# A change to a kernel

A Trainium2 kernel in Tile for eight cores. Each change is traced through the code before it is run; then its result is given, and at the end why.

## The inputs

From the reference program:

~~~python
kernel_name = 'mk_audio_tower_d1_tok_audfeat512_r4_32d3b5'
~~~

The reference program's inputs, by name, type and shape, before any split over the cores:

~~~text
x: bfloat16 [128, 256, 128]
L0_tok_W: bfloat16 [1, 128]
L0_tok_b: bfloat16 [1]
L0_attn_W_Q: bfloat16 [128, 128]
L0_attn_W_K: bfloat16 [128, 128]
L0_attn_W_V: bfloat16 [128, 128]
L0_attn_W_G: bfloat16 [128, 128]
L0_attn_W_O: bfloat16 [128, 128]
L0_attn_gn_weight: bfloat16 [128]
L0_attn_gn_bias: bfloat16 [128]
L0_ffn_Wg: bfloat16 [128, 8]
L0_ffn_W1: bfloat16 [8, 128, 512]
L0_ffn_b1: bfloat16 [8, 512]
L0_ffn_W2: bfloat16 [8, 512, 128]
L0_ffn_b2: bfloat16 [8, 128]
L0_ffn_ln_g: bfloat16 [128]
L0_ffn_ln_b: bfloat16 [128]
L0_ffn_out_g: bfloat16 [128]
L0_ffn_out_b: bfloat16 [128]
~~~

## The kernel

This version passes the check below.

~~~python
import heapq
import numpy as np
import ml_dtypes
from concourse import mybir
BF = mybir.dt.bfloat16
F32 = mybir.dt.float32
U32 = mybir.dt.uint32
I32 = mybir.dt.int32
ACT = mybir.ActivationFunctionType
OP = mybir.AluOpType
EPS = 1e-5
G = 2
NB = 16
NBG = NB // G
TG = 512 // G
TI = TG // 128
NBLK = 2 * NBG
PREP = 0.9
LEAD = 5
def input_shard_spec():
    return {"x": (("core_a", "core_b", "hbm"), None, None)}
class Plan:
    def __init__(self):
        self.free = {}
        self.now = 0.0
        self.lag = 0.0
        self.local = {}
        self.heap = []
        self.count = 0
    def op(self, eng, dur):
        nominal = self.local.get(eng, self.now)
        start = max(nominal, self.free.get(eng, 0.0))
        self.local[eng] = nominal + dur
        self.free[eng] = start + dur
        if eng != "P":
            self.lag = max(self.lag, start - nominal)
    def launch(self, t, gen, bias=0.0):
        heapq.heappush(self.heap, (t + bias, self.count, t, bias, gen))
        self.count += 1
    def run(self):
        while self.heap:
            _, k, t, bias, gen = heapq.heappop(self.heap)
            self.now, self.lag, self.local = t, 0.0, {}
            try:
                t = t + next(gen)
            except StopIteration:
                continue
            t += self.lag
            heapq.heappush(self.heap, (t + bias, k, t, bias, gen))
class Engine:
    def __init__(self, eng, key, plan):
        self.eng, self.key, self.plan = eng, key, plan
    def __getattr__(self, name):
        fn = getattr(self.eng, name)
        def call(*args, **kw):
            out = kw["out"] if "out" in kw else args[0]
            n = int(np.prod(out.shape[1:]))
            if self.key == "T":
                dur = 0.005 if "tile_position" in kw and out.shape[0] == 32 else 0.0007 * n + 0.01
            elif self.key == "S":
                dur = 0.055 + 0.00083 * n
            elif self.key == "V":
                dur = 0.066 + 0.00105 * n
            else:
                dur = 0.66 if kw.get("op") == OP.pow else 0.4
            self.plan.op(self.key, dur)
            return fn(*args, **kw)
        return call
def _consts():
    p = np.arange(128)
    ident = np.eye(128, dtype=np.float32)
    g16 = np.where((p[:, None] // 16) == np.arange(8)[None, :], 1.0 / 16, 0.0)
    gam = 1.0 - np.exp2(-5.0 - np.arange(8))
    t = np.arange(32)
    d = t[None, :] - t[:, None]
    decay = np.stack([np.where(d >= 0, np.exp(d * np.log(gm)), 0.0) * 0.25 for gm in gam], axis=1)
    decay = np.tile(decay.reshape(32, 256), (4, 1))
    dmask = np.zeros((128, NBLK), np.float32)
    rowoff = np.zeros((128, 1), np.float32)
    for i in range(NBLK):
        r = 32 * (i % 4) + i // 4
        dmask[r, i] = 1.0
        rowoff[r] = 128.0 * (i % 2)
    c1 = np.concatenate([ident, dmask, g16], axis=1).astype(ml_dtypes.bfloat16)
    bmask = ((p[:, None] // 32) % 2 == np.arange(2)[None, :]).astype(np.float32)
    iot = np.stack([2.0 * p, 2.0 * p + 1], axis=1)
    e8 = np.tile(np.arange(8)[None, :], (128, 1))
    cf = np.concatenate([iot, rowoff, np.full((128, 1), EPS), e8, np.full((128, 16), -0.5),
                         np.full((128, 4), 0.5), bmask], axis=1).astype(np.float32)
    return c1, cf, decay.astype(np.float32)
def kernel(tc, ins, outs):
    nc = tc.nc
    Y = nc.sync
    plan = Plan()
    V, S, P, T = nc.vector, nc.scalar, nc.gpsimd, nc.tensor
    x, out = ins["x"], outs[0]
    c1n, cfn, dcn = _consts()
    c1d = nc.inline_tensor(c1n, name="c1d")
    dcd = nc.inline_tensor(dcn, name="dcd")
    cfd = nc.inline_tensor(cfn, name="cfd")
    with tc.sbuf_pool(name="w", bufs=1) as wp, tc.sbuf_pool(name="s", bufs=1) as sp, \
            tc.psum_pool(name="ps", bufs=1) as pp:
        turn = [0, 0]
        def bank(k, shape, dt, name):
            return pp.tile(shape, dt, name=name, offset=2048 * k)
        def single(g, shape, dt, name):
            turn[g] += 1
            return bank(2 * g + turn[g] % 2, shape, dt, name)
        def double(k, shape, dt, name):
            return bank(4 + 2 * (k % 2), shape, dt, name)
        xs = wp.tile([128, NB, 2, 128], BF, name="xs")
        c1 = wp.tile([128, c1n.shape[1]], BF, name="c1")
        decay = wp.tile([128, 8, 32], F32, name="decay")
        cf = wp.tile([128, cfn.shape[1]], F32, name="cf")
        wz = wp.tile([128, 63], BF, name="wz")
        onesb = wp.tile([128, 128], BF, name="onesb")
        wkqg = wp.tile([128, 5, 128], BF, name="wkqg")
        wvi = wp.tile([128, 2, 128], BF, name="wvi")
        vz = [wp.tile([128, TI, 2, 4, 64], BF, name=f"vz{g}") for g in range(G)]
        onesrow = wp.tile([1, 512], BF, name="onesrow")
        o128 = wp.tile([1, 128], BF, name="o128")
        V.memset(onesb[:], 1.0)
        V.memset(wz[:], 0.0)
        V.memset(wkqg[:, 0:4, :], 0.0)
        for g in range(G):
            V.memset(vz[g][:], 0.0)
        V.memset(onesrow[:], 1.0)
        V.memset(o128[:], 1.0 / 128)
        vec = wp.tile([128, 4], BF, name="vec")
        col = lambda n: ins[n].rearrange("(d o) -> d o", o=1)
        wqkvg = wp.tile([128, 4, 128], BF, name="wqkvg")
        w1 = wp.tile([128, 8, 512], BF, name="w1")
        b1 = wp.tile([1, 4096], BF, name="b1")
        gnb = wp.tile([1, 128], BF, name="gnb")
        wg = wp.tile([128, 8], BF, name="wg")
        b2 = wp.tile([8, 128], BF, name="b2")
        wo0 = wp.tile([128, 128], BF, name="wo0")
        ogb = wp.tile([128, 2, 128], BF, name="ogb")
        w2 = wp.tile([128, 8, 4, 128], BF, name="w2")
        def load_x(q):
            Y.dma_start(out=xs[:, 4 * q:4 * q + 4, :, :].rearrange("p b r d -> p b (r d)"),
                        in_=x[4 * q:4 * q + 4].rearrange("b (p r) d -> p b (r d)", r=2))
        def load_w1(q):
            Y.dma_start(out=w1[:, 2 * q:2 * q + 2, :], in_=ins["L0_ffn_W1"][2 * q:2 * q + 2].rearrange("e d h -> d e h"))
        def load_w(eng, i):
            eng.dma_start(out=wqkvg[:, i, :], in_=ins["L0_attn_W_" + "KQVG"[i]][:, :])
        S.dma_start(out=c1[:], in_=c1d[:, :])
        load_x(0)
        load_x(1)
        S.dma_start(out=wz[:, 31:32], in_=ins["L0_tok_W"].rearrange("o d -> d o"))
        P.dma_start(out=vec[:, 0:1], in_=col("L0_ffn_ln_g"))
        load_w(Y, 2)
        S.dma_start(out=cf[:], in_=cfd[:, :])
        S.preload_act_table(ACT.Gelu_apprx_tanh)
        P.dma_start(out=vec[:, 1:2], in_=col("L0_ffn_ln_b"))
        load_w(Y, 1)
        load_w(P, 0)
        load_w1(0)
        P.dma_start(out=b1[:], in_=ins["L0_ffn_b1"].rearrange("(o e) h -> o (e h)", o=1))
        load_w1(1)
        load_w(P, 3)
        load_x(2)
        P.dma_start(out=vec[:, 2:3], in_=col("L0_attn_gn_weight"))
        load_x(3)
        P.dma_start(out=decay[:].rearrange("p h t -> p (h t)"), in_=dcd[:, :])
        Y.dma_start(out=wo0[:], in_=ins["L0_attn_W_O"][:, :])
        P.dma_start(out=gnb[:], in_=ins["L0_attn_gn_bias"].rearrange("(o d) -> o d", o=1))
        load_w1(2)
        load_w1(3)
        Y.dma_start(out=wg[:], in_=ins["L0_ffn_Wg"][:, :])
        Y.dma_start(out=b2[:], in_=ins["L0_ffn_b2"][:, :])
        Y.dma_start(out=ogb[:, 0, :], in_=ins["L0_ffn_out_g"].rearrange("(o d) -> o d", o=1).broadcast_to([128, 128]))
        Y.dma_start(out=ogb[:, 1, :], in_=ins["L0_ffn_out_b"].rearrange("(o d) -> o d", o=1).broadcast_to([128, 128]))
        for q in range(2):
            Y.dma_start(out=w2[:, 4 * q:4 * q + 4].rearrange("p e c d -> p e (c d)"),
                        in_=ins["L0_ffn_W2"][4 * q:4 * q + 4].rearrange("e (p c) d -> p e (c d)", c=4))
        identb, dmask, g16 = c1[:, 0:128], c1[:, 128:128 + NBLK], c1[:, 128 + NBLK:136 + NBLK]
        iot, rowoff, epsc, e8, mh, ph, bmask = (cf[:, 0:2], cf[:, 2:3], cf[:, 3:4], cf[:, 4:12], cf[:, 12:28], cf[:, 28:32],
                                                cf[:, 32:34])
        identf = wp.tile([128, 128], F32, name="identf")
        jcb = wp.tile([128, 128], BF, name="jcb")
        vecf = wp.tile([128, 4], F32, name="vecf")
        mm = wp.tile([128, 128], BF, name="mm")
        lnb128 = wp.tile([128, 1], F32, name="lnb128")
        wgf = wp.tile([128, 8], F32, name="wgf")
        wo = wp.tile([128, 128], BF, name="wo")
        w1p = wp.tile([128, 8, 512], BF, name="w1p")
        lng, lnb, gnw = (vecf[:, i:i + 1] for i in range(3))
        st = [dict() for _ in range(G)]
        def prep_a():
            V.tensor_scalar(out=jcb[:], in0=identb, scalar1=-1.0 / 128, scalar2=None, op0=OP.add)
            P.tensor_copy(out=wvi[:, 1, :], in_=identb)
            P.tensor_copy(out=identf[:], in_=identb)
            yield 2.4
            V.tensor_copy(out=vecf[:, 0:2], in_=vec[:, 0:2])
            V.tensor_scalar(out=lnb128[:], in0=lnb, scalar1=1.0 / 128, scalar2=None, op0=OP.mult)
            V.tensor_scalar(out=mm[:], in0=jcb[:], scalar1=lng, scalar2=lnb128[:], op0=OP.mult, op1=OP.add)
            yield 5.0
            P.tensor_copy(out=vecf[:, 2:3], in_=vec[:, 2:3])
            P.tensor_scalar(out=wo[:], in0=wo0[:], scalar1=0.5, scalar2=None, op0=OP.mult)
            yield 5.0
            P.tensor_copy(out=wgf[:], in_=wg[:])
        def centre():
            ps = bank(2, [128, 3, 128], F32, "wps")
            T.matmul(ps[:].rearrange("p a b -> p (a b)"), lhsT=jcb[:], rhs=wqkvg[:, 0:3].rearrange("p a b -> p (a b)"), start=True, stop=True)
            yield 0.6
            vs = wp.tile([128, 8], F32, name="vs")
            vc = wp.tile([128, 128], F32, name="vc")
            S.copy(out=vc[:], in_=ps[:, 2, :])
            yield 0.35
            V.tensor_reduce(out=vs[:], in_=vc[:].rearrange("p (h k) -> p h k", k=16), axis=mybir.AxisListType.X, op=OP.add)
            pr2 = lambda a: a.rearrange("p (g r k) -> p g r k", r=2, k=32)
            for r in range(2):
                S.copy(out=pr2(wkqg[:, 2 + r, :])[:, :, r, :], in_=pr2(ps[:, 1, :])[:, :, r, :])
            pr = lambda a: a.rearrange("p (h e k) -> p h e k", e=2, k=16)
            for e in range(2):
                S.copy(out=pr(wkqg[:, e, :])[:, :, e, :], in_=pr(ps[:, 0, :])[:, :, e, :])
            yield 0.35
            V.scalar_tensor_tensor(out=wvi[:, 0, :].rearrange("p (h k) -> p h k", k=16),
                                   in0=vs[:].unsqueeze(2).broadcast_to([128, 8, 16]), scalar=-1.0 / 16,
                                   in1=vc[:].rearrange("p (h k) -> p h k", k=16), op0=OP.mult, op1=OP.add)
        def warm(n):
            ps = bank(7, [128, 512], F32, "warm")
            for _ in range(n):
                T.matmul(ps[:].rearrange("p (a b) -> p a b", a=4), lhsT=onesb[:], rhs=onesb[:].unsqueeze(1).broadcast_to([128, 4, 128]), start=True, stop=True)
            yield 0.1
        def centre_gate():
            ps = bank(3, [128, 128], F32, "wpg")
            T.matmul(ps[:], lhsT=jcb[:], rhs=wqkvg[:, 3, :], start=True, stop=True)
            yield 0.4
            S.copy(out=wkqg[:, 4, :], in_=ps[:])
        def prep_w1(es, k):
            for e in es:
                ps = bank(k + e % 2, [128, 512], F32, "w1ps")
                T.matmul(ps[:], lhsT=mm[:], rhs=w1[:, e, :], start=True, stop=False)
                T.matmul(ps[:], lhsT=o128[:], rhs=b1[:, 512 * e:512 * e + 512], start=False, stop=True)
                yield PREP
                S.copy(out=w1p[:, e, :], in_=ps[:])
        def front(g):
            t, b0, s = str(g), g * NBG, st[g]
            sb = lambda shape, dt, name: sp.tile(shape, dt, name=name + t)
            xT = sb([128, NBG, 2, 128], BF, "xT")
            for q in range(2):
                dst = xT[:, 4 * q:4 * q + 4].rearrange("p b r t -> p (b r t)")
                tp = [bank((2 * q if g == 0 else (2, 6)[q]) + k, [128, 512], BF, "tp") for k in range(2)]
                for bl in range(4):
                    for r in range(2):
                        c = (bl % 2 * 2 + r) * 128
                        T.transpose(tp[bl // 2][:, c:c + 128], xs[:, b0 + 4 * q + bl, r, :], identb)
                if q == 0:
                    yield 1.0
                V.tensor_copy(out=dst[:, 0:512], in_=tp[0][:])
                S.copy(out=dst[:, 512:1024], in_=tp[1][:])
            yield 1.0
            sc = single(g, [128, 128], F32, "sc")
            for i in range(NBLK):
                bl, half = i // 2, i % 2
                j, k = i % 4, i // 4
                T.matmul(sc[32 * j:32 * j + 32, :].rearrange("p (t r) -> p r t", r=2), lhsT=wz[:, 31 - k:63 - k],
                         rhs=xT[:, bl, :, 64 * half:64 * half + 64],
                         start=(k == 0), stop=(k == NBLK // 4 - 1), tile_position=(0, 32 * j))
                if i == 7:
                    yield 0.8
            yield 0.5
            if g == 0:
                launch(0.0, prep_w1(range(0, 3), 6))
                launch(1.3, centre())
                launch(2.2, centre_gate())
            m = sb([128, 2, 8], F32, "m")
            idx = sb([128, 2, 8], U32, "idx")
            mr = sb([128, 128], F32, "mr")
            V.max(out=m[:, 0, :], in_=sc[:])
            yield 0.33
            V.match_replace(out=mr[:], in_to_replace=m[:, 0, :], in_values=sc[:], imm_value=-3.0e38)
            yield 0.2
            V.max_index(out=idx[:, 0, :], in_max=m[:, 0, :], in_values=sc[:])
            V.max(out=m[:, 1, :], in_=mr[:])
            yield 0.53
            V.max_index(out=idx[:, 1, :], in_max=m[:, 1, :], in_values=mr[:])
            yield 0.33
            ir = sb([128, NBLK, 16], BF, "ir")
            V.scalar_tensor_tensor(out=ir[:], in0=idx[:].rearrange("p a b -> p (a b)").unsqueeze(1).broadcast_to([128, NBLK, 16]),
                                   scalar=rowoff, in1=dmask.unsqueeze(2).broadcast_to([128, NBLK, 16]), op0=OP.add, op1=OP.mult)
            yield 0.55
            ib = single(g, [128, NBLK * 16], F32, "ib")
            T.matmul(ib[:], lhsT=onesb[:], rhs=ir[:].rearrange("p i j -> p (i j)"), start=True, stop=True)
            yield 0.4
            ibs = sb([128, NBLK * 16], BF, "ibs")
            S.copy(out=ibs[:], in_=ib[:])
            yield 0.42
            oh = sb([128, 2, NBG, 32], BF, "oh")
            for r in range(2):
                V.tensor_scalar(out=oh[:, r].rearrange("p b j -> p (b j)"), in0=ibs[:], scalar1=iot[:, r:r + 1], scalar2=None, op0=OP.is_equal)
            yield 0.55
            hp = single(g, [128, TG], F32, "hp")
            for b in range(NBG):
                for r in range(2):
                    T.matmul(hp[:, 32 * b:32 * b + 32], lhsT=xs[:, b0 + b, r, :], rhs=oh[:, r, b, :], start=(r == 0), stop=(r == 1))
            yield 0.65
            hT = sb([128, TG], BF, "hT")
            S.copy(out=hT[:], in_=hp[:])
            yield 0.45
            hv = []
            for i in range(TI):
                hv.append(single(g, [128, 2, 128], F32, f"hv{i}"))
                T.matmul(hv[i][:].rearrange("p a b -> p (a b)"), lhsT=hT[:, 128 * i:128 * i + 128],
                         rhs=wvi[:].rearrange("p a b -> p (a b)"), start=True, stop=True)
            kq = double(g, [128, 4, TG], F32, "kq")
            for i in (2, 3, 0, 1):
                T.matmul(kq[:, i, :], lhsT=wkqg[:, i, :], rhs=hT[:], start=True, stop=True)
            if g == 0:
                launch(0.0, prep_w1(range(3, 4), 6))
            yield 0.45
            s6 = sb([128, TI, 6], F32, "s6a")
            mv = sb([128, TI, 2], F32, "mva")
            for i in range(TI):
                V.bn_stats(out=s6[:, i, :], in_=hv[i][:, 1, :])
            yield 0.4
            for i in range(TI):
                V.bn_aggr(out=mv[:, i, :], in_=s6[:, i, :])
            kE = sb([128, 2, TG], BF, "kE")
            qT = sb([128, 2, TG], BF, "qT")
            S.copy(out=qT[:], in_=kq[:, 2:4, :])
            S.copy(out=kE[:], in_=kq[:, 0:2, :])
            yield 0.3
            ve = sb([128, TI], F32, "ve")
            r2 = sb([128, TI], F32, "r2")
            rs = sb([128, TI], F32, "rs")
            er = sb([128, TI], F32, "er")
            r2m = sb([128, TI, 2], F32, "r2m")
            V.tensor_scalar(out=ve[:], in0=mv[:, :, 1], scalar1=EPS, scalar2=None, op0=OP.add)
            yield 0.2
            P.tensor_tensor(out=rs[:], in0=ve[:], in1=mh[:, 0:TI], op=OP.pow)
            P.tensor_scalar(out=er[:], in0=ve[:], scalar1=EPS, scalar2=None, op0=OP.mult)
            V.reciprocal(out=r2[:], in_=ve[:])
            yield 0.2
            V.tensor_tensor(out=r2m[:], in0=r2[:].unsqueeze(2).broadcast_to([128, TI, 2]), in1=bmask.unsqueeze(1).broadcast_to([128, TI, 2]), op=OP.mult)
            yield 0.2
            for i in range(TI):
                src = hv[i][:, 0, :].rearrange("p (h e k) -> p h e k", e=2, k=16)
                dst = [vz[g][:, i, r].rearrange("p h (x k) -> p h x k", k=16)[:, :, ::3, :] for r in range(2)]
                for r in range(2):
                    if i == 0:
                        V.tensor_scalar(out=dst[r], in0=src, scalar1=r2m[:, i, r:r + 1], scalar2=None, op0=OP.mult)
                    else:
                        S.activation(out=dst[r], in_=src, func=ACT.Copy, scale=r2m[:, i, r:r + 1])
            pm = sb([128, 2, TI, 2, 2, 32], BF, "pm")
            s_ = double(g, [128, 2, 512], F32, "s_")
            for i in range(TI):
                for r in range(2):
                    for e in range(2):
                        for bl in range(4):
                            for gg in range(2):
                                b, c = 4 * i + bl, 32 * (4 * i + 2 * r + e)
                                T.matmul(s_[32 * bl:32 * bl + 32, gg, c:c + 32], lhsT=kE[64 * gg:64 * gg + 64, e, 32 * b:32 * b + 32],
                                         rhs=qT[64 * gg:64 * gg + 64, r, 32 * b:32 * b + 32], start=True, stop=True,
                                         tile_position=(64 * gg, 32 * bl))
            yield 0.6
            for i in range(TI):
                V.tensor_tensor(out=pm[:, :, i].rearrange("p g r e t -> p g (r e t)"), in0=s_[:, :, 128 * i:128 * i + 128],
                                in1=decay[:].rearrange("p (g h) t -> p g (h t)", g=2), op=OP.mult)
            xa = sb([128, TI, 128], BF, "xa")
            for i in range(TI):
                S.activation(out=xa[:, i, :], in_=hv[i][:, 1, :], func=ACT.Copy, scale=rs[:, i:i + 1])
            yield 0.85
            rp = double(g, [128, 2, 512], F32, "rp")
            for i in range(TI):
                for bp in range(2):
                    for e in range(2):
                        for hp_ in range(4):
                            for g2 in range(2):
                                c = 32 * (2 * i + bp)
                                T.matmul(rp[32 * hp_:32 * hp_ + 32, g2, c:c + 32], lhsT=vz[g][64 * g2:64 * g2 + 64, i, bp, hp_, 32 * e:32 * e + 32],
                                         rhs=pm[64 * g2:64 * g2 + 64, hp_ // 2, i, hp_ % 2, e, :], start=(e == 0), stop=(e == 1),
                                         tile_position=(64 * g2, 32 * hp_))
            R = single(g, [128, TG], BF, "R")
            for i in range(TI):
                T.transpose(R[:, 128 * i:128 * i + 128], xa[:, i, :], identb)
            yield 0.55
            rpv = rp[:, :, 0:128].rearrange("p g (i x) -> p i g x", i=TI)
            shp = lambda a: a.rearrange("p (i g x) -> p i g x", i=TI, g=2)
            sq = sb([128, TG], BF, "sq")
            S.activation(out=shp(sq[:]), in_=rpv, func=ACT.Square)
            yield 0.45
            rgb = single(g, [128, 512], F32, "rgb")
            vr = rgb[:, TG:TG + TI * 8].rearrange("p (i h) -> p i h", i=TI)
            for i in range(TI):
                T.matmul(vr[:, i, :], lhsT=sq[:, 128 * i:128 * i + 128], rhs=g16, start=True, stop=True)
            xaT = sb([128, TG], BF, "xaT")
            S.copy(out=xaT[:], in_=R[:])
            yield 0.35
            vre = sb([128, TI, 8], F32, "vre")
            rgt = sb([128, TI, 8], F32, "rgt")
            ta = sb([128, TI, 8], F32, "ta")
            rc = sb([128, TG], F32, "rc")
            V.tensor_tensor(out=vre[:], in0=vr, in1=er[:].unsqueeze(2).broadcast_to([128, TI, 8]), op=OP.add)
            yield 0.2
            V.tensor_scalar(out=rgt[:].bitcast(I32), in0=vre[:].bitcast(I32), scalar1=-0.5, scalar2=1597463007.0, op0=OP.mult, op1=OP.add)
            gp = single(g, [128, TG], F32, "gp")
            T.matmul(gp[:], lhsT=wkqg[:, 4, :], rhs=xaT[:], start=True, stop=False)
            T.matmul(gp[:], lhsT=gnb[:], rhs=onesrow[:, :TG], start=False, stop=False)
            yield 0.2
            if g == 0:
                launch(0.0, prep_w1(range(4, 5), 6))
            for k in range(2):
                V.tensor_tensor(out=ta[:], in0=rgt[:], in1=rgt[:], op=OP.mult)
                yield 0.21
                V.scalar_tensor_tensor(out=ta[:], in0=ta[:], scalar=-0.5, in1=vre[:], op0=OP.mult, op1=OP.mult)
                yield 0.21
                V.scalar_tensor_tensor(out=rgt[:], in0=ta[:], scalar=1.5, in1=rgt[:], op0=OP.add, op1=OP.mult)
                yield 0.21
            rgx = sb([128, TI, 8, 16], BF, "rgx")
            V.tensor_copy(out=rgx[:], in_=rgt[:].unsqueeze(3).broadcast_to([128, TI, 8, 16]))
            V.tensor_scalar(out=shp(rc[:]), in0=rpv, scalar1=gnw, scalar2=None, op0=OP.mult)
            yield 0.35
            for i in range(TI):
                T.matmul(rgb[:, 128 * i:128 * i + 128], lhsT=rgx[:, i].rearrange("p h k -> p (h k)"), rhs=identb, start=True, stop=True)
            yield 0.4
            nrm = sb([128, TG], BF, "nrm")
            V.tensor_tensor(out=nrm[:], in0=rgb[:, 0:TG], in1=rc[:], op=OP.mult)
            s["free"] = True
            yield 0.5
            T.matmul(gp[:], lhsT=identb, rhs=nrm[:], start=False, stop=True)
            yield 0.4
            th = sb([128, TG], F32, "th")
            S.activation(out=th[:], in_=gp[:], func=ACT.Tanh, scale=0.5)
            yield 0.42
            sil = sb([128, TG], BF, "sil")
            V.scalar_tensor_tensor(out=sil[:], in0=th[:], scalar=1.0, in1=gp[:], op0=OP.add, op1=OP.mult)
            h2 = single(g, [128, TI, 128], F32, "h2")
            yield 0.5
            for i in range(TI):
                T.matmul(h2[:, i, :], lhsT=sil[:, i::TI], rhs=wo[:], start=True, stop=False)
                T.matmul(h2[:, i, :], lhsT=hT[:, i::TI], rhs=identb, start=False, stop=True)
            if g == 0:
                launch(0.0, prep_w1(range(5, 8), 4))
            yield 0.6
            s6 = sb([128, TI, 6], F32, "s6b")
            mv2 = sb([128, TI, 2], F32, "mvb")
            for i in range(TI):
                V.bn_stats(out=s6[:, i, :], in_=h2[:, i, :])
            yield 0.4
            for i in range(TI):
                V.bn_aggr(out=mv2[:, i, :], in_=s6[:, i, :])
            yield 0.3
            v2 = sb([128, TI], F32, "v2")
            rz = sb([128, TI], F32, "rz")
            q = sb([128, TI], F32, "q")
            rho = sb([128, TI], F32, "rho")
            V.tensor_scalar(out=v2[:], in0=mv2[:, :, 1], scalar1=1.0 + EPS, scalar2=EPS * EPS, op0=OP.mult, op1=OP.add)
            yield 0.2
            P.tensor_tensor(out=rz[:], in0=v2[:], in1=mh[:, 0:TI], op=OP.pow)
            V.tensor_scalar(out=q[:], in0=mv2[:, :, 1], scalar1=EPS, scalar2=None, op0=OP.add)
            h2b = sb([128, TI, 128], F32, "h2b")
            V.tensor_tensor(out=h2b[:], in0=h2[:], in1=ogb[:, 1, :].unsqueeze(1).broadcast_to([128, TI, 128]), op=OP.add)
            V.reciprocal(out=q[:], in_=q[:])
            yield 0.9
            z = sb([128, TI, 128], F32, "z")
            zp = single(g, [128, TG], F32, "zp")
            for i in range(TI):
                V.tensor_scalar(out=z[:, i, :], in0=h2[:, i, :], scalar1=mv2[:, i, 0:1], scalar2=rz[:, i:i + 1], op0=OP.subtract, op1=OP.mult)
                yield 0.35
                T.transpose(zp[:, 128 * i:128 * i + 128], z[:, i, :], identf)
            yield 0.5
            zT = sb([128, TG], BF, "zT")
            S.activation(out=zT[:], in_=zp[:], func=ACT.Copy, bias=1.0)
            s["zT"] = zT
            yield 0.3
            xnT = sb([128, TG], F32, "xnT")
            V.tensor_scalar(out=xnT[:], in0=zp[:], scalar1=lng, scalar2=lnb, op0=OP.mult, op1=OP.add)
            V.tensor_tensor(out=q[:], in0=q[:], in1=v2[:], op=OP.mult)
            P.tensor_tensor(out=rho[:], in0=q[:], in1=ph[:, 0:TI], op=OP.pow)
            acc = sb([128, TI, 128], F32, "acc")
            for i in range(TI):
                P.tensor_scalar(out=acc[:, i, :], in0=z[:, i, :], scalar1=rho[:, i:i + 1], scalar2=None, op0=OP.mult)
            yield 0.6
            lp = single(g, [128, TI, 8], F32, "lp")
            for i in range(TI):
                T.matmul(lp[:, i, :], lhsT=xnT[:, 128 * i:128 * i + 128], rhs=wgf[:], start=True, stop=True)
            yield 0.6
            mx = sb([128, TI, 8], F32, "mx")
            mi = sb([128, TI, 8], U32, "mi")
            for i in range(TI):
                V.max(out=mx[:, i, :], in_=lp[:, i, :])
            yield 0.29
            dl = sb([128, TI, 2], F32, "dl")
            V.tensor_tensor(out=dl[:], in0=mx[:, :, 0:2], in1=mx[:, :, 0:2][:, :, ::-1], op=OP.subtract)
            for i in range(TI):
                V.max_index(out=mi[:, i, :], in_max=mx[:, i, :], in_values=lp[:, i, :])
            yield 0.2
            cn = sb([128, TI, 2], F32, "cn")
            S.activation(out=cn[:], in_=dl[:], func=ACT.Tanh, scale=0.5)
            ee = sb([128, TI, 2, 8], F32, "ee")
            cw = sb([128, TI, 8], F32, "cw")
            cq = sb([128, TI, 2], F32, "cq")
            for k in range(2):
                V.tensor_tensor(out=ee[:, :, k, :], in0=e8.unsqueeze(1).broadcast_to([128, TI, 8]),
                                in1=mi[:, :, k:k + 1].broadcast_to([128, TI, 8]), op=OP.is_equal)
            yield 0.3
            V.tensor_scalar(out=cq[:], in0=cn[:], scalar1=0.5, scalar2=0.5, op0=OP.mult, op1=OP.add)
            yield 0.2
            V.tensor_tensor(out=ee[:], in0=ee[:], in1=cq[:].unsqueeze(3).broadcast_to([128, TI, 2, 8]), op=OP.mult)
            yield 0.25
            V.tensor_tensor(out=cw[:], in0=ee[:, :, 0, :], in1=ee[:, :, 1, :], op=OP.add)
            s.update(cw=cw, acc=acc, h2b=h2b)
            yield 0.3
            cp = single(g, [8, TG], F32, "cp")
            for i in range(TI):
                T.transpose(cp[:, 128 * i:128 * i + 128], cw[:, i, :], identf)
            yield 0.5
            cT = sb([8, TG], BF, "cT")
            V.tensor_copy(out=cT[:], in_=cp[:])
            yield 0.5
            bp_ = single(g, [128, TI, 128], F32, "bp")
            for i in range(TI):
                T.matmul(bp_[:, i, :], lhsT=cT[:, 128 * i:128 * i + 128], rhs=b2[:], start=True, stop=True)
            yield 0.45
            V.tensor_tensor(out=acc[:], in0=acc[:], in1=bp_[:], op=OP.add)
            s["bias"] = True
        items = [(g, e) for g in range(G) for e in range(8)]
        hbs = {}
        def moe_up():
            for k, (g, e) in enumerate(items):
                while "zT" not in st[g] or k - LEAD > len(hbs_done):
                    yield 0.1
                hb = hbs[k] = sp.tile([128, 4, TG], BF, name="hb", tag="hb", bufs=LEAD + 2)
                ps = double(k, [128, 4, TG], F32, "hps")
                for c in range(4):
                    T.matmul(ps[:, c, :], lhsT=w1p[:, e, c::4], rhs=st[g]["zT"][:], start=True, stop=True)
                yield 0.7
                S.activation(out=hb[:], in_=ps[:], func=ACT.Gelu_apprx_tanh)
                yield 0.3
        hbs_done = []
        def moe_down():
            for k, (g, e) in enumerate(items):
                s = st[g]
                while "cw" not in s or len(hbs) < min(k + 3, 16):
                    yield 0.1
                op_ = single(0, [128, TI, 128], F32, "op")
                for i in range(TI):
                    for c in range(4):
                        T.matmul(op_[:, i, :], lhsT=hbs[k][:, c, 128 * i:128 * i + 128], rhs=w2[:, e, c, :], start=(c == 0), stop=(c == 3))
                hbs_done.append(k)
                yield 0.75
                for i in range(TI):
                    V.scalar_tensor_tensor(out=s["acc"][:, i, :], in0=op_[:, i, :], scalar=s["cw"][:, i, e:e + 1], in1=s["acc"][:, i, :], op0=OP.mult, op1=OP.add)
                if e == 7:
                    s["done"] = True
                yield 0.3
        def finish(g):
            s = st[g]
            while "done" not in s or "bias" not in s:
                yield 0.1
            t = str(g)
            acc, h2b = s["acc"], s["h2b"]
            s6 = sp.tile([128, TI, 6], F32, name="s6c" + t)
            mv3 = sp.tile([128, TI, 2], F32, name="mvc" + t)
            for i in range(TI):
                V.bn_stats(out=s6[:, i, :], in_=acc[:, i, :])
            yield 0.5
            for i in range(TI):
                V.bn_aggr(out=mv3[:, i, :], in_=s6[:, i, :])
            yield 0.5
            r3 = sp.tile([128, TI], F32, name="r3" + t)
            if g == G - 1:
                S.activation(out=r3[:], in_=mv3[:, :, 1], func=ACT.Abs_reciprocal_sqrt, bias=epsc, scale=1.0)
            else:
                V.tensor_scalar(out=r3[:], in0=mv3[:, :, 1], scalar1=EPS, scalar2=None, op0=OP.add)
                P.tensor_tensor(out=r3[:], in0=r3[:], in1=mh[:, 0:TI], op=OP.pow)
            u = sp.tile([128, TI, 128], F32, name="u" + t)
            o = sp.tile([128, TI, 128], BF, name="o" + t)
            for i in range(TI):
                V.scalar_tensor_tensor(out=u[:, i, :], in0=acc[:, i, :], scalar=mv3[:, i, 0:1], in1=ogb[:, 0, :], op0=OP.subtract, op1=OP.mult)
                yield 0.5
            yield 0.5
            for i in range(TI):
                V.scalar_tensor_tensor(out=o[:, i, :], in0=u[:, i, :], scalar=r3[:, i:i + 1], in1=h2b[:, i, :], op0=OP.mult, op1=OP.add)
                yield 0.5
            s["o"] = o
        V, S, P, T = Engine(V, "V", plan), Engine(S, "S", plan), Engine(P, "P", plan), Engine(T, "T", plan)
        def launch(dt, gen, bias=0.0):
            plan.launch(plan.now + dt, gen, bias)
        launch(9.0, warm(6))
        launch(11.5, prep_a())
        launch(11.6, front(0))
        launch(18.9, front(1), 0.15)
        launch(17.6, moe_up(), 0.2)
        launch(17.6, moe_down(), 0.25)
        launch(30.0, finish(0), 0.4)
        launch(30.0, finish(1))
        engines = {mybir.EngineType.PE, mybir.EngineType.DVE, mybir.EngineType.Activation, mybir.EngineType.Pool}
        with tc.manual_schedule(engines=engines):
            plan.run()
        ev = [wp.tile([128, 8, TI * 128], BF, name=f"every{g}") for g in range(G)]
        orow = out.rearrange("b t d -> (b t) d").rearrange("(r g p i) d -> g p r (i d)", r=8, g=G, p=128)
        with tc.collective(replica_groups=[list(range(8))], shared_outs=[e[:] for e in ev], sems=G) as cc:
            sems = cc.sems
            for g in range(G):
                cc.remote_dma_broadcast_einops(ev[g][:], st[g]["o"][:].rearrange("p i d -> p (i d)"), remote_sem=sems[g], repeat="R p f -> S p R f")
            for g in range(G):
                cc.wait_inc(sems[g], 16, acquire=[ev[g][:]])
                Y.dma_start(out=orow[g], in_=ev[g][:])
~~~

## The check

Each version is built for the chip and then run in the instruction-level simulator with its race detector on. The run must end, and the outputs must be finite and agree with the reference within bounds. A version can fail by a data race, a semaphore race, a deadlock, NaN or inf, wrong values, a read of memory that it has not written, or a refusal by the build. The simulator fills memory that was never written with NaN and refuses most reads of bytes that still belong to an earlier tile. Tile gives a tile its slot at its first write; tiles of one tag take their slots in the order in which the code first writes them, while other ready work may be reordered; a deadlock over slots is found when the kernel is built.

## Change 1, to the kernel above

~~~diff
--- before.py
+++ after.py
@@ -235,12 +235,16 @@
                 T.matmul(ps[:], lhsT=mm[:], rhs=w1[:, e, :], start=True, stop=False)
                 T.matmul(ps[:], lhsT=o128[:], rhs=b1[:, 512 * e:512 * e + 512], start=False, stop=True)
                 yield PREP
+                while e >= 2 and "ibs" not in st[0]:
+                    yield 0.1
                 S.copy(out=w1p[:, e, :], in_=ps[:])
         def front(g):
             t, b0, s = str(g), g * NBG, st[g]
             sb = lambda shape, dt, name: sp.tile(shape, dt, name=name + t)
             xT = sb([128, NBG, 2, 128], BF, "xT")
             for q in range(2):
+                while g == 1 and q == 1 and "hT" not in st[0]:
+                    yield 0.1
                 dst = xT[:, 4 * q:4 * q + 4].rearrange("p b r t -> p (b r t)")
                 tp = [bank((2 * q if g == 0 else (2, 6)[q]) + k, [128, 512], BF, "tp") for k in range(2)]
                 for bl in range(4):
@@ -287,6 +291,7 @@
             yield 0.4
             ibs = sb([128, NBLK * 16], BF, "ibs")
             S.copy(out=ibs[:], in_=ib[:])
+            s["ibs"] = ibs
             yield 0.42
             oh = sb([128, 2, NBG, 32], BF, "oh")
             for r in range(2):
@@ -299,17 +304,16 @@
             yield 0.65
             hT = sb([128, TG], BF, "hT")
             S.copy(out=hT[:], in_=hp[:])
+            s["hT"] = hT
             yield 0.45
             hv = []
             for i in range(TI):
                 hv.append(single(g, [128, 2, 128], F32, f"hv{i}"))
                 T.matmul(hv[i][:].rearrange("p a b -> p (a b)"), lhsT=hT[:, 128 * i:128 * i + 128],
                          rhs=wvi[:].rearrange("p a b -> p (a b)"), start=True, stop=True)
-            kq = double(g, [128, 4, TG], F32, "kq")
-            for i in (2, 3, 0, 1):
-                T.matmul(kq[:, i, :], lhsT=wkqg[:, i, :], rhs=hT[:], start=True, stop=True)
-            if g == 0:
-                launch(0.0, prep_w1(range(3, 4), 6))
+            qk = [bank(4 + 2 * g + i, [128, 2, TG], F32, "qk") for i in range(2)]
+            for i in range(4):
+                T.matmul(qk[i // 2][:, i % 2, :], lhsT=wkqg[:, (i + 2) % 4, :], rhs=hT[:], start=True, stop=True)
             yield 0.45
             s6 = sb([128, TI, 6], F32, "s6a")
             mv = sb([128, TI, 2], F32, "mva")
@@ -320,8 +324,8 @@
                 V.bn_aggr(out=mv[:, i, :], in_=s6[:, i, :])
             kE = sb([128, 2, TG], BF, "kE")
             qT = sb([128, 2, TG], BF, "qT")
-            S.copy(out=qT[:], in_=kq[:, 2:4, :])
-            S.copy(out=kE[:], in_=kq[:, 0:2, :])
+            S.copy(out=qT[:], in_=qk[0][:])
+            S.copy(out=kE[:], in_=qk[1][:])
             yield 0.3
             ve = sb([128, TI], F32, "ve")
             r2 = sb([128, TI], F32, "r2")
@@ -524,7 +528,7 @@
                 while "zT" not in st[g] or k - LEAD > len(hbs_done):
                     yield 0.1
                 hb = hbs[k] = sp.tile([128, 4, TG], BF, name="hb", tag="hb", bufs=LEAD + 2)
-                ps = double(k, [128, 4, TG], F32, "hps")
+                ps = double(k if "free" in st[1] else 0, [128, 4, TG], F32, "hps")
                 for c in range(4):
                     T.matmul(ps[:, c, :], lhsT=w1p[:, e, c::4], rhs=st[g]["zT"][:], start=True, stop=True)
                 yield 0.7
@@ -583,7 +587,7 @@
         launch(9.0, warm(6))
         launch(11.5, prep_a())
         launch(11.6, front(0))
-        launch(18.9, front(1), 0.15)
+        launch(18.3, front(1), 0.4)
         launch(17.6, moe_up(), 0.2)
         launch(17.6, moe_down(), 0.25)
         launch(30.0, finish(0), 0.4)
~~~

### Trace

1. The diff, hunk by hunk.
 - `prep_w1`: from `e >= 2`, the ScalarE copy into `w1p[:, e, :]` is traced only once `"ibs"` is in `st[0]`; the PSUM tile `w1ps` stays open meanwhile.
 - `front`, top: for `g == 1`, `q == 1`, tracing waits for `"hT"` in `st[0]`; this touches `tp` in banks 6 and 7.
 - `ibs`: adds the marker `s["ibs"]`.
 - `hT` to `kq`: adds `s["hT"]`; the two-bank `kq` becomes two one-bank `qk` tiles; two lines are removed, `if g == 0:` and `launch(0.0, prep_w1(range(3, 4), 6))`.
 - The copies into `qT` and `kE` now read `qk[0]` and `qk[1]`.
 - `moe_up`: `hps` uses banks 4-5 until `"free"` is in `st[1]`, then alternates with 6-7.
 - `front(1)` starts at 18.3 with bias 0.4, instead of 18.9 with 0.15.

2. Can the loop on `"ibs"` spin for ever? `front(0)` waits on no marker: its new loop needs `g == 1`. It reaches `s["ibs"] = ibs` by yields alone, starting at 11.6. The nominal yields up to that line are 1.0+1.0+0.8+0.5+0.33+0.2+0.53+0.33+0.55+0.4 = 5.64, so the marker comes near 17.24, later with lag. The loop ends.

3. Does bank 6 or 7 get a new tile while a held `w1ps` still has its copy to come? `prep_w1(range(0, 3), 6)` is launched near 14.9.
 - e=0: bank 6, matmuls near 14.9, copy near 15.8.
 - e=1: bank 7, copy near 16.7.
 - e=2: bank 6, matmuls near 16.7, copy near 17.6, after the marker at 17.24.

 The next tenants of 6 and 7 are `tp` of `front(1)`, `q == 1`. These come only after `s["hT"] = hT`, which follows `ibs` by 0.42+0.55+0.65 = 1.62. The held copy polls every 0.1, so it is traced first, and the hand-over is ordered.

4. `front(1)`, `q == 0`, at 18.3 takes banks 2 and 3. `centre` uses bank 2 from about 16.2, with its last read near 17.15. `centre_gate` uses bank 3 from about 17.1, with its copy near 17.5. Both precede 18.3 on the nominal times. The new loop stands at the top of the `q == 1` trip, after both `q == 0` copies have been traced, so no `tp` read is left pending. On the `q == 1` trip the transposes and copies are traced with no yield between them.

5. Are the `qk` tiles correct? Each is [128, 2, 256] fp32, 2·256·4 = 2048 bytes, exactly one bank. For g=0 they are banks 4 and 5, for g=1 banks 6 and 7. For i=0,1, `(i + 2) % 4` gives 2,3, the query planes, in `qk[0]`. For i=2,3 it gives 0,1, the key planes, in `qk[1]`. So `qT` receives planes 2,3 and `kE` planes 0,1, as before. Two groups share a bank, but each is one matmul with `start=True, stop=True`; a later `first_mm` clears bits and not data, as the Trainium skill's PSUM page states. Nothing is lost, and ScalarE may read PSUM.

6. `hps` and `front(1)`: before `"free"` is in `st[1]`, every trip uses banks 4-5. In `moe_up` the Gelu of trip k is traced before the matmuls of trip k+1, so one bank pair serves in sequence. `s["free"] = True` follows the last reads of `rp` in banks 6-7 (`sq` and `rc`), so a later odd k takes a drained pair. Of the remaining preparation, e=4 sits in bank 6 from about 23.86 to 24.76. `qk` of `front(1)` first takes bank 6 near 26.0, since its `hT` follows its `m` by about 3.96 and `m` is near 21.6. These nominal times leave room.

7. The removed launch. Which experts are still prepared? The launches left in the code are:
 - `launch(0.0, prep_w1(range(0, 3), 6))`: e = 0, 1, 2.
 - `launch(0.0, prep_w1(range(4, 5), 6))`: e = 4.
 - `launch(0.0, prep_w1(range(5, 8), 4))`: e = 5, 6, 7.

 Is e = 3 moved elsewhere? The first launch lies between the hunks at old lines 235 and 287, and no hunk changes it; `range(0, 3)` stops at 2. The condition `e >= 2` delays a copy and adds no trip. The diff adds no launch of `prep_w1`.

8. Does anything else write `w1p[:, 3, :]`? `w1p` is allocated by `wp.tile([128, 8, 512], BF, name="w1p")`. There is no memset of it and no DMA into it; `load_w1` fills `w1`, the raw weights. Its only writer is `S.copy(out=w1p[:, e, :], in_=ps[:])`. Plane 3, 512·2 = 1024 bytes per partition, therefore has no writer.

9. Is plane 3 read? `items` is every `(g, e)` with e from 0 to 7. Trip k=3 is (0, 3) and issues four matmuls with `lhsT=w1p[:, e, c::4]`, c = 0..3, which together cover all 512 columns of plane 3. Trip k=11 does the same for g=1. Trips k=0..2 read written planes. No condition skips an expert: routing enters only later, through `s["cw"]`. A zero routing weight would not hide it, because the bytes are NaN and NaN times zero is still NaN in `acc`.

10. Could a blocked build or a race come first? The waits in `moe_up` need `"zT"` and `len(hbs_done)`. For k=3, `k - LEAD` is -2, so the trip is traced without waiting for `moe_down`. The other changed places closed above on the nominal trace times, with lag possible but no cycle of markers: `front(1)` waits on `front(0)`, which waits on neither.

11. The weighing. One fault is certain on every schedule: expert 3's prepared up-projection weights are never produced, and the k=3 matmuls consume them. The bank moves and new loops look sound. The first event is the read of unwritten bytes of `w1p`; NaN in `hps`, `hb`, `acc` and the output would be its consequence. The forecast is a failure as a read of never-written memory, with NaN as the other way the same fault may be reported.

Verdict before the run: it reads memory that it has not written, or goes out of bounds (chance of passing: 3 in 100).

### Result

The version read memory that it had not written, or went out of bounds.

~~~text
concourse.bass_interp.WorkerFailure: Worker process crashed during simulation: 1 (exit code 1), 2 (exit code 1), 3 (exit code 1), 4 (exit code 1), 5 (exit code 1), 6 (exit code 1), 7 (exit code 1), 8 (exit code 1)
Worker 1 raised RuntimeError: Attempt to read data for sbuf tensor w1p_168 (id: 35) accessed memory that's uninitialized
(The other workers' errors are in this exception's `raised`, and on stderr.)
~~~

## Trying a fix

Steps 7 to 9 found this: `w1p_168` is `w1p`, whose plane 3 lost its writer with `prep_w1(range(3, 4), 6)`. A repair must prepare expert 3; the first launch does so before `tp` of `front(1)` takes bank 7, whereas the old place could leave its copy pending there.

~~~diff
--- before.py
+++ after.py
@@ -268,5 +268,5 @@
             yield 0.5
             if g == 0:
-                launch(0.0, prep_w1(range(0, 3), 6))
+                launch(0.0, prep_w1(range(0, 4), 6))
                 launch(1.3, centre())
                 launch(2.2, centre_gate())
~~~

All eight planes of `w1p` get a writer. Expert 3 uses bank 7 from about 17.6, with its copy near 18.5. `front(1)` takes bank 7 again no earlier than 19.3, and only after `hT`, 1.62 after `ibs`. Lag could narrow that gap; a late `ibs` still leaves roughly 0.6. A second fault in the bank moves for `hps` or `qk` is possible, but the nominal times leave room. Chance of passing: 88 in 100.

The patched version passed the check.

The run confirms that a writer for plane 3 was all this check lacked; the patched version was not run on a chip. The patch cures the fault and keeps the new banks and loops, but moves expert 3's preparation ahead of group 0's `hT`. The times and gaps in the forecast are nominal. No marker ties a copy into `w1p` to the trip of `moe_up` that reads it; that order still rests on them.

## Why change 1 failed

The deciding rule, that memory must be written before it is read, is stated by the check and the message. Before the change, the separate launch over `range(3, 4)` supplied the index that lies between `range(0, 3)` and `range(4, 5)`.

A chip would be harmed too: by the code, expert 3's matmuls would multiply leftover SBUF contents.

The trace in hindsight. Steps 7 to 9 decided it.

Step 6 is false where it says e=4 is in bank 6 "from about 23.86 to 24.76". By the printed yields `vre` is traced at 23.86, and the e=4 launch follows two yields of 0.2 later, so the span is 24.26 to 25.16. It still ends before `qk` at about 26.0.

Step 6 left out e = 5 to 7 in banks 4-5; nominally they end near 30.79, before `zT` of group 0 near 31.69.

The result settles that the read came first. The patched version keeps the new banks and loops and passes.

To carry over. When a change removes or moves the launch of a generator that fills slices of a shared buffer, list the index ranges still launched and compare them with every index the consumer reads.
